# A change to a kernel

A Trainium2 kernel in raw Bass. Each change is traced through the code before it is run; then its result is given, and at the end why.

## The inputs

From the reference program:

~~~python
kernel_name = 'mk_seq_postln_d1_jaxref_r8_70a1f8'
_drawn_inputs = setup_inputs
def setup_inputs(seed: int=0):
    np.random.seed(seed)
    _w = jnp.asarray
    def _L0_attn_setup():
        import jax, jax.numpy as jnp
        import numpy as np
        LN_EPS = 1e-05
        key = jax.random.key(seed)
        ks = jax.random.split(key, 5)
        B, S, E, H = (4, 128, 128, 16)
        sd = E ** (-0.5)
        return {'x': jax.random.normal(ks[0], (B, S, E), jnp.float32), 'Wq': jax.random.normal(ks[1], (E, E), jnp.float32) * sd, 'Wk': jax.random.normal(ks[2], (E, E), jnp.float32) * sd, 'Wv': jax.random.normal(ks[3], (E, E), jnp.float32) * sd, 'bias_table': jax.random.normal(ks[4], (2 * S - 1, H), jnp.float32) * 0.02, 'ln_gamma': jnp.ones((E,), jnp.float32), 'ln_beta': jnp.zeros((E,), jnp.float32)}
    _L0_attn_in = _L0_attn_setup()
    def _L0_ffn_setup():
        import jax, jax.numpy as jnp
        import numpy as np
        B, T, D, FF, E, TOP_K = (8, 256, 128, 512, 8, 2)
        key = jax.random.key(seed)
        kx, kr, k1, k2 = jax.random.split(key, 4)
        x = jax.random.normal(kx, (B, T, D), dtype=jnp.float32)
        Wr = jax.random.normal(kr, (E, D), dtype=jnp.float32) * 0.02
        W1 = jax.random.normal(k1, (E, D, FF), dtype=jnp.float32) * 0.02
        W2 = jax.random.normal(k2, (E, FF, D), dtype=jnp.float32) * 0.02
        return {'x': x, 'Wr': Wr, 'W1': W1, 'W2': W2}
    _L0_ffn_in = _L0_ffn_setup()
    _d = {'L0_attn_x': _L0_attn_in['x'], 'L0_attn_Wq': _L0_attn_in['Wq'], 'L0_attn_Wk': _L0_attn_in['Wk'], 'L0_attn_Wv': _L0_attn_in['Wv'], 'L0_attn_bias_table': _L0_attn_in['bias_table'], 'L0_attn_ln_gamma': _L0_attn_in['ln_gamma'], 'L0_attn_ln_beta': _L0_attn_in['ln_beta'], 'L0_ffn_Wr': _L0_ffn_in['Wr'], 'L0_ffn_W1': _L0_ffn_in['W1'], 'L0_ffn_W2': _L0_ffn_in['W2']}
    _x0 = _d['L0_attn_x']
    _d['L0_attn_x'] = jax.random.normal(jax.random.fold_in(jax.random.key(seed), 1), (2, 1024, 128), dtype=_x0.dtype)
    del _x0
    return _d
def setup_inputs(seed=0):
    import zlib
    import numpy as np
    out = dict(_drawn_inputs(seed))
    spreads = {'L0_attn_ln_gamma': (1.0, 0.2), 'L0_attn_ln_beta': (0.0, 0.1)}
    factors = {}
    for name, (base, spread) in spreads.items():
        noise = np.random.default_rng([zlib.crc32(name.encode()), seed]).standard_normal(out[name].shape)
        drawn = base * np.exp(spread * noise) if base else spread * noise
        out[name] = jnp.asarray(drawn.astype(out[name].dtype))
    for name, factor in factors.items():
        out[name] = (out[name] * factor).astype(out[name].dtype)
    return out
~~~

## The kernel

This version passes the check below. Parts that the changes do not touch are left out, as marked.

~~~python
from contextlib import ExitStack
import numpy as np
import concourse.bass as bass
from concourse import mybir
F32 = mybir.dt.float32
BF16 = mybir.dt.bfloat16
I32 = mybir.dt.int32
U32 = mybir.dt.uint32
ALU = mybir.AluOpType
ACT = mybir.ActivationFunctionType
AX_X = mybir.AxisListType.X
P = 128
B, S, E = 2, 1024, 128
H = 16
D = E // H
N = B * S
NT = N // P
TABLE = 255
SCALE = float(E) ** -0.5
LN_EPS = 1e-5
NE, FF = 8, 512
CHUNK = 2 * N // NE
FC = FF // P
Q_PARTS = [0, 0, 0, 1, 1, 2]
K_PARTS = [0, 1, 2, 0, 1, 0]
ROWS = D * len(Q_PARTS)
MROWS = 3
HROWS = 64
KROWS = ROWS + MROWS
PAIRS = H // 2
HALF = 512
GH = 4
NG = H // GH
KC = S // P
UNITS = B * (S // HALF) * NG
GROUP = 3
TILES = [(c, hh) for c in range(KC) for hh in range(GH)]
GROUPS = [TILES[i:i + GROUP] for i in range(0, len(TILES), GROUP)]
GPU = len(GROUPS)
RING = 4
ITER_UNITS = NG
ITERS = UNITS // ITER_UNITS
GPI = GPU * ITER_UNITS
ST = HALF // P
VW = 32
ROWF = E + 1
UNIT_DMAS = 5
ROUTE_UNIT = 1
ZROWS = 4
V_ITER = 15
CONST_STEPS = 22
SAFE = 36.0
def build(nc, x_rows, x_t, w_qkv_t, bias_toeplitz, bias_last, gamma, beta, wr_t, w1, w2, out):
    ctx = ExitStack()
    with ctx:
        def sb(name, shape, dt=F32):
            return ctx.enter_context(nc.sbuf_tensor(name, shape, dt))
        def psum(name, shape, dt=F32):
            return ctx.enter_context(nc.psum_tensor(name, shape, dt))
        def sem(name):
            return ctx.enter_context(nc.semaphore(name))
        q_op = nc.dram_tensor("q_op", (B, PAIRS, 2, KROWS, S), BF16, kind="Internal").ap()
        k_op = nc.dram_tensor("k_op", (B, PAIRS, 2, KROWS, S), BF16, kind="Internal").ap()
        by_rank = nc.dram_tensor("by_rank", (NE * N, ROWF), F32, kind="Internal").ap()
        by_slot = nc.dram_tensor("by_slot", (2 * N, E), F32, kind="Internal").ap()
# ... lines 66 to 69 left out
        is_safe = sb("is_safe", [1, 1], I32)
        row_max = sb("row_max", [P, GH * KC])
        neg_max = sb("neg_max", [GH * KC, 2, P])
        max_part = sb("max_part", [GH * KC, MROWS, P], BF16)
        xt_sb = sb("xt_sb", [P, N])
        wqkv_sb = sb("wqkv_sb", [P, 3 * E])
        part = [sb(f"part{j}", [P, 2, N], BF16) for j in range(3)]
        resid = sb("resid", [P, 2, HALF])
        v_aug = sb("v_aug", [P, B * KC, H * VW])
        toep = sb("toep", [P, H, 2 * P])
        last_bc = sb("last_bc", [P, E])
        gamma_bc = sb("gamma_bc", [P, E])
        beta_bc = sb("beta_bc", [P, E])
        xb = sb("xb", [P, NT, E])
        wr_sb = sb("wr_sb", [P, NE])
        wr_c = sb("wr_c", [P, NE])
        ident = sb("ident", [P, P])
        ones = sb("ones", [P, P])
        tri = sb("tri", [P, P], BF16)
        ones_bf = sb("ones_bf", [P, P], BF16)
        pad_rows = sb("pad_rows", [B * PAIRS * 2, 2, HALF], BF16)
        zero_fill = sb("zero_fill", [P, ZROWS * ROWF])
        vsum = sb("vsum", [P, B, 3, E])
        ubase = sb("ubase", [P, B, 3, E])
        corr_t = sb("corr_t", [P, B * NG, 2 * P])
        bias_out = sb("bias_out", [P, NT, E])
        q_g = [sb(f"q_g{i}", [P, 2, HALF], BF16) for i in range(2)]
        k_g = [sb(f"k_g{i}", [P, 2, S], BF16) for i in range(2)]
        v_g = [sb(f"v_g{i}", [P, KC, GH * VW]) for i in range(2)]
        probs = sb("probs", [P, RING, GROUP, HALF])
        out_t = [sb(f"out_t{i}", [P, HALF]) for i in range(2)]
# ... lines 101 to 152 left out
        bank = [psum(f"bank{i}", [P, HALF]) for i in range(2)]
# ... lines 154 to 159 left out
        part1_ready = sem("part1_ready")
        resid_ready = sem("resid_ready")
        part2_ready = sem("part2_ready")
        part3_ready = sem("part3_ready")
# ... lines 164 to 177 left out
        v_copied = sem("v_copied")
        vsum_ready = sem("vsum_ready")
        base_ready = sem("base_ready")
        corr_ready = sem("corr_ready")
        corr_copied = sem("corr_copied")
# ... lines 183 to 193 left out
        v_step = sem("v_step")
# ... lines 195 to 232 left out
        SETUP_SLOTS = [scores[i // 3][:, i % 3, :] for i in range(6)] + [bank[0][:], bank[1][:]]
        def settle(engine):
            engine.sem_inc(settled, 1)
        def piece(j, i):
            b, t, th = i // 4, i % 2, i // 2 % 2
            return part[j][:, t, b * S + th * HALF:b * S + (th + 1) * HALF]
        def store_part(engine, b, j):
            for t, op, parts in ((0, q_op, Q_PARTS), (1, k_op, K_PARTS)):
                for i in range(len(parts)):
                    if parts[i] == j:
                        engine.dma_start(op[b, :, :, i * D:(i + 1) * D, :].rearrange("p a d s -> (p a) d s"),
                                         part[j][:, t, b * S:(b + 1) * S]).then_inc(parts_stored[b], 16)
        block = ctx.enter_context(nc.Block())
        @block.sync
        def _(sp):
# ... lines 248 to 251 left out
            sp.dma_start(toep[:], bias_toeplitz).then_inc(aux_loaded[0], 16)
            sp.dma_start(last_bc[:], bias_last.broadcast_to([P, E])).then_inc(aux_loaded[4], 16)
            for j, ready in enumerate((part1_ready, part2_ready, part3_ready)):
                sp.wait_ge(ready, 4)
# ... lines 256 to 261 left out
            with sp.Fori(0, B) as b:
                sp.wait_ge(batch_stored, b + 1)
                settle(sp)
                with sp.Fori(0, S // HALF) as half:
                    for g in range(NG):
                        i = g % 2
                        sp.wait_ge(unit_done, sp.snap(b * (NG * S // HALF) + half * NG + g + 1))
                        qs = bass.ds(half * HALF, HALF)
                        for a in range(2):
# ... lines 271 to 273 left out
                            sp.dma_start(q_g[i][rows, :, :], q_op[bass.ds(b, 1), 2 * g:2 * g + 2, a, :, qs]
                                         .rearrange("o p r s -> r (o p) s")).then_inc(operands_loaded[i], 16)
                        sp.dma_start(v_g[i][:], v_aug[:, bass.ds(b * KC, KC), g * GH * VW:(g + 1) * GH * VW]
                                     ).then_inc(operands_loaded[i], 16)
            with sp.Fori(0, NE // 2) as c2:
# ... lines 279 to 299 left out
        def _(pool):
            steps = [0]
            def step(ins):
                steps[0] += 1
                ins.then_inc(const_step, 1)
# ... lines 305 to 307 left out
            for i, op in enumerate((q_op, k_op)):
                pool.dma_start(op.rearrange("b p a r s -> (b p a) r s")[:, ROWS:KROWS, :]
                               .rearrange("x r (h s) -> x (r h) s", s=HALF),
                               pad_rows[:, i:i + 1, :].broadcast_to([B * PAIRS * 2, MROWS * S // HALF, HALF])
                               ).then_inc(pads_stored, 16)
            step(nc.gpsimd.memset(ones[:], 1.0))
            step(nc.gpsimd.memset(ident[:], 0.0))
            step(nc.gpsimd.memset(ones_bf[:], 1.0))
# ... lines 316 to 324 left out
            va = v_aug[:].rearrange("p c (h w) -> p c h w", w=VW)
            step(nc.gpsimd.memset(va[:, 0:KC, :, D:VW], 0.0))
            step(nc.gpsimd.memset(va[:, KC:, :, D:VW], 0.0))
            pool.wait_ge(const_step, 14)
            step(nc.gpsimd.memset(va[:, :, :, D:D + 1], 1.0))
            step(nc.gpsimd.memset(expo[:], -0.5))
            step(nc.gpsimd.iota(iota8[:], pattern=[[0, ST], [1, NE]], base=0, channel_multiplier=0,
                                allow_small_or_imprecise_dtypes=True))
            step(nc.gpsimd.iota(ids[:], pattern=[[1, 2], [2 * P, NT]], base=0, channel_multiplier=2))
            step(nc.gpsimd.iota(slot_j[:], pattern=[[P, 4 * NE]], base=0, channel_multiplier=1,
                                allow_small_or_imprecise_dtypes=True))
            step(nc.gpsimd.memset(carry[:], 0.0))
            step(nc.gpsimd.memset(carry_bf[:], 0.0))
# ... lines 338 to 346 left out
            pool.dma_start(xb[:], x_rows.rearrange("(t p) d -> p t d", p=P)).then_inc(aux_loaded[1], 16)
            pool.dma_start(gamma_bc[:], gamma.broadcast_to([P, E])).then_inc(aux_loaded[2], 16)
            pool.dma_start(beta_bc[:], beta.broadcast_to([P, E])).then_inc(aux_loaded[3], 16)
            pool.wait_ge(aux_loaded[1], 16)
            pool.wait_ge(aux_loaded[3], 16)
            nc.gpsimd.tensor_tensor(xb[:], xb[:], beta_bc[:].unsqueeze(1).broadcast_to([P, NT, E]), ALU.add
                                    ).then_inc(xb_ready, 1)
            fill = by_rank.rearrange("(p f r) d -> p f (r d)", p=P, r=ZROWS)
            n_fill = fill.shape[1]
            for i in range(2):
                pool.wait_ge(operands_loaded[i], 2 * UNIT_DMAS * 16)
                pool.dma_start(fill[:, i * n_fill // 2:(i + 1) * n_fill // 2, :],
                               zero_fill[:].unsqueeze(1).broadcast_to([P, n_fill // 2, ZROWS * ROWF])
                               ).then_inc(rank_zeroed, 16)
            pool.sem_inc(pay_free, 1)
            g_steps = [0]
            def own(ins, base=0):
                g_steps[0] += 1
                ins.then_inc(g_step, 1)
                pool.wait_ge(g_step, base + g_steps[0])
                settle(pool)
            def inverse_roots(n, base):
                own(nc.gpsimd.tensor_scalar(var_eps[:, 0:n], mv[:, 0:n, 1], LN_EPS, None, ALU.add), base)
                nc.gpsimd.tensor_tensor(rstd[:, 0:n], var_eps[:, 0:n], expo[:, 0:n], ALU.pow).then_inc(rstd_ready, 1)
            G_ITER = 5
# ... lines 372 to 396 left out
            def gather(i):
                for t in range(4):
                    pool.indirect_dma_start(out=xg[i][:, t, :], out_offset=None, in_=by_rank,
                                            in_offset=bass.IndirectOffsetOnAxis(ap=gidx[i][:, t:t + 1], axis=0)
                                            ).then_inc(gathered[i], 16)
            def take_slots(i, c):
                return nc.gpsimd.tensor_copy(slot_to[:, bass.ds(c * 4, 4)].unsqueeze(2), xg[i][:, :, E:E + 1].bitcast(I32))
            def scatter(i, c):
                for t in range(4):
                    pool.indirect_dma_start(out=by_slot, in_=y_g[i][:, t, :], in_offset=None,
                                            out_offset=bass.IndirectOffsetOnAxis(ap=sidx[i][:, t:t + 1], axis=0)
                                            ).then_inc(slots_sent[i], 16)
            def work_off(i, c, base, turned=True, ahead=True):
                if turned:
                    pool.wait_ge(xg_turned, c + 2)
# ... lines 412 to 451 left out
        def _(act):
            act.dma_start(wr_sb[:], wr_t).then_inc(aux_loaded[5], 16)
            for i in range(9):
                if i < 8:
                    act.wait_ge(proj_ready, i + 1)
                    nc.scalar.copy(piece(0, i), SETUP_SLOTS[i]).then_inc(part1_ready, 1)
                if i > 0:
                    act.wait_ge(resid_ready, i)
                    nc.scalar.copy(piece(1, i - 1), resid[:, (i - 1) % 2, :]).then_inc(part2_ready, 1)
            for i in range(4):
                act.wait_ge(v_ready, i + 1)
                nc.scalar.copy(v_aug[:, 4 * i:4 * i + 4, :].rearrange("p c (h w) -> p c h w", w=VW)[:, :, :, 0:D],
                               SETUP_SLOTS[i].rearrange("p (c h d) -> p c h d", c=4, d=D)).then_inc(v_copied, 1)
            for n in range(B * NG):
                act.wait_ge(corr_ready, n + 1)
                nc.scalar.copy(corr_t[:, n, :], bank[n % 2][:, 0:2 * P]).then_inc(corr_copied, 1)
            act.wait_ge(safe_known, 1)
            with act.If(act.value_load(is_safe[:]) == 0):
                act.wait_ge(batch_stored, 2)
                for i in range(2):
                    act.wait_ge(operands_loaded[i], UNIT_DMAS * 16)
                with act.Fori(0, B) as b:
                    for g in range(NG):
                        for a in range(2):
                            rows = slice(a * HROWS, a * HROWS + KROWS)
                            for op, to in ((k_op, max_k), (q_op, max_q)):
                                act.dma_start(to[rows, :, :],
                                              op[bass.ds(b, 1), 2 * g:2 * g + 2, a].rearrange("o p r s -> r (o p) s")
                                              ).then_inc(max_loaded, 16)
                        act.wait_ge(max_split, act.snap(b * NG + g + 1))
                        for j in range(MROWS):
                            act.dma_start(q_op[bass.ds(b, 1), 2 * g:2 * g + 2, :, ROWS + j, :]
                                          .rearrange("o p a (t s) -> (o p a) t s", s=P),
                                          max_part[:, j, :]).then_inc(max_stored, 16)
                        act.wait_ge(max_stored, act.snap(b * (NG * MROWS * 16) + (g + 1) * MROWS * 16))
                    settle(act)
                for i in range(2):
                    for a in range(2):
                        act.dma_start(q_g[i][a * HROWS:a * HROWS + KROWS, :, :],
                                      q_op[0, 2 * i:2 * i + 2, a, :, 0:HALF].rearrange("p r s -> r p s")
                                      ).then_inc(max_loaded, 16)
                act.wait_ge(max_loaded, B * NG * 64 + 64)
            act.sem_inc(maxima_known, 1)
            with act.Fori(0, ITERS) as it:
                for n in range(GPI):
                    size = len(GROUPS[n % GPU])
                    act.wait_ge(scores_ready, act.snap(it * GPI + n + 1))
                    nc.scalar.activation(probs[:, n % RING, 0:size, :], scores[n % 2][:, 0:size, :], ACT.Exp,
                                         scale=SCALE).then_inc(probs_ready, 1)
            act.wait_ge(gap_ready, 1)
            nc.scalar.activation(e_gap[:], gap[:], ACT.Exp).then_inc(e_ready, 1)
            act.wait_ge(const_step, CONST_STEPS)
            nc.scalar.activation(act_spare[:], ones[:, 0:1], ACT.Gelu)
            with act.Fori(0, NE // 2) as c2:
                for i in range(2):
                    for f in range(FC):
                        act.wait_ge(hidden_ready, act.snap(c2 * (2 * FC) + i * FC + f + 1))
                        nc.scalar.activation(h_t[i][:, f, :], SETUP_SLOTS[f], ACT.Gelu).then_inc(gelu_done, 1)
            act.wait_ge(weights_ready, 1)
            for q in range(4):
                act.wait_ge(slots_loaded[q], 16)
                for t in range(ST * q, ST * (q + 1)):
                    ins = nc.scalar.activation(slots[:, t, 0:E], slots[:, t, 0:E], ACT.Identity,
                                               scale=w_pair[:, 0, t:t + 1])
                ins.then_inc(slot0_weighted, 1)
            for q in range(4):
                act.wait_ge(shift_ready, q + 1)
                for t in range(ST * q, ST * (q + 1) if q < 3 else NT - ST // 2):
                    ins = nc.scalar.activation(x1_all[:, t, :], x1_all[:, t, :], ACT.Identity,
                                               bias=shift[:, t:t + 1], scale=rstd[:, t:t + 1])
                ins.then_inc(out_ready, 1)
        @block.tensor
        def _(pe):
            pe.sem_inc(unit_done, 2)
            pe.sem_inc(chunk_done, 2)
            pe.wait_ge(wx_loaded[4], 16)
            def keep_clock_up(n):
                for _ in range(n):
                    nc.tensor.matmul(bank[1][:], ones_bf[:], part[0][:, 0, 0:HALF], start=True, stop=True)
            for i in range(8):
                b, t, th = i // 4, i % 2, i // 2 % 2
                if t == 0:
                    pe.wait_ge(wx_loaded[2 * b + th], 16)
                tok = b * S + th * HALF
                nc.tensor.matmul(SETUP_SLOTS[i], wqkv_sb[:, t * E:(t + 1) * E], xt_sb[:, tok:tok + HALF],
                                 start=True, stop=True).then_inc(proj_ready, 1)
            for i in range(4):
                pe.wait_ge(resid_ready, i + 1)
                for c in range(4):
                    tok = (4 * i + c) * P
                    last = nc.tensor.matmul(SETUP_SLOTS[i][:, c * E:(c + 1) * E], xt_sb[:, tok:tok + P],
                                            wqkv_sb[:, 2 * E:3 * E], start=True, stop=True)
                last.then_inc(v_ready, 1)
            pe.wait_ge(const_step, CONST_STEPS)
            pe.wait_ge(aux_loaded[0], 16)
            pe.wait_ge(aux_loaded[5], 16)
            for b in range(B):
                for g in range(NG):
                    n = b * NG + g
                    if n == 0:
                        pe.wait_ge(resid_ready, 8)
                    if g == 0:
                        pe.wait_ge(v_copied, 2 * (b + 1))
                    if n == NG:
                        pe.wait_ge(bound_ready, 1)
                        nc.tensor.matmul(SETUP_SLOTS[4][0:1, 0:P], bound[:], ident[:], start=True, stop=True
                                         ).then_inc(bound_turned, 1)
                    if n >= 2:
                        pe.wait_ge(corr_copied, n - 1)
                    if n == NG + 2:
                        for bb in range(B):
                            pe.wait_ge(vsum_ready, bb + 1)
                            last = nc.tensor.matmul(SETUP_SLOTS[2 + 3 * bb][:, 0:3 * E], ones[:],
                                                    vsum[:, bb].rearrange("p k e -> p (k e)"), start=True, stop=True)
                        last = nc.tensor.matmul(SETUP_SLOTS[5][:, 3 * E:3 * E + NE], ones[:], wr_sb[:],
                                                start=True, stop=True)
                        last.then_inc(base_ready, 1)
                    for kc, cols in ((KC - 1, slice(0, 2 * P)), (KC - 2, slice(P, 2 * P))):
                        for hh in range(GH):
                            h = GH * g + hh
                            last = nc.tensor.matmul(bank[n % 2][32 * hh:32 * hh + VW, 0:cols.stop - cols.start],
                                                    v_aug[:, b * KC + kc, h * VW:(h + 1) * VW], toep[:, h, cols],
                                                    start=(kc == KC - 1), stop=(kc == KC - 2))
                    last.then_inc(corr_ready, 1)
            for b in range(B):
                pe.wait_ge(corr_copied, NG * (b + 1))
                if b == 1:
                    pe.wait_ge(safe_known, 1)
                for g in range(NG):
                    for st in range(2):
                        last = nc.tensor.transpose(scores[b][:, st, g * P:(g + 1) * P],
                                                   corr_t[:, b * NG + g, st * P:(st + 1) * P], ident[:])
                last.then_inc(corr_turned, 1)
            keep_clock_up(14)
            pe.wait_ge(bias_ready, 2)
            pe.wait_ge(wr_centred, 1)
            def score_group(n, i, k, u):
                if k == 0:
                    pe.wait_ge(operands_loaded[i], u)
                for j, (c, hh) in enumerate(GROUPS[k]):
                    pair, a = hh // 2, hh % 2
                    rows = slice(a * HROWS, (a + 1) * HROWS)
                    last = nc.tensor.matmul(scores[n % 2][:, j, :], k_g[i][rows, pair, c * P:(c + 1) * P],
                                            q_g[i][rows, pair, :], start=True, stop=True)
                last.then_inc(scores_ready, 1)
            def value_group(n, i, k):
                for j, (c, hh) in enumerate(GROUPS[k]):
                    last = nc.tensor.matmul(bank[i][32 * hh:32 * hh + VW, :], v_g[i][:, c, hh * VW:(hh + 1) * VW],
                                            probs[:, n % RING, j, :], start=(c == 0), stop=(c == KC - 1))
                if k == GPU - 1:
                    last.then_inc(unit_done, 1)
            def turn_outputs(u, it, wait):
                i = u % 2
                pe.wait_ge(out_copied, wait)
                for st in range(ST):
                    last = nc.tensor.transpose(bank[i][:, st * P:(st + 1) * P], out_t[i][:, st * P:(st + 1) * P],
                                               ident[:])
                last.then_inc(out_turned, 1)
            def turn_y(it, units_read):
                pe.wait_ge(y_ln_ready, it + 1)
                pe.wait_ge(out_read, units_read + 1)
                for t in range(ST):
                    last = nc.tensor.transpose(bank[0][:, t * P:(t + 1) * P], y_ln[:, t, :], ident[:])
                last.then_inc(y_ln_turned, 1)
            def route_logits(it):
                pe.wait_ge(y_ln_t_copied, it + 1)
                for t in range(ST):
                    last = nc.tensor.matmul(bank[0][:, t * NE:(t + 1) * NE], y_ln_t[:, t * P:(t + 1) * P], wr_c[:],
                                            start=True, stop=True)
                last.then_inc(logits_ready, 1)
            def route_ranks(it):
                pe.wait_ge(mask_ready, it + 1)
                for t in range(ST):
                    o = bank[0][:, t * NE:(t + 1) * NE]
                    nc.tensor.matmul(o, ones_bf[:], carry_bf[:], start=True, stop=False)
                    for s in range(t):
                        nc.tensor.matmul(o, ones_bf[:], mask[:, s, :], start=False, stop=False)
                    last = nc.tensor.matmul(o, tri[:], mask[:, t, :], start=False, stop=True)
                last.then_inc(ranks_ready, 1)
            def unit(u, it, hooks=(), ahead=True):
                i = u % 2
                hooks = dict(hooks)
                for k in range(GPU):
                    n = u * GPU + k
                    pe.wait_ge(probs_ready, it * GPI + n + 1)
                    if k + 2 < GPU:
                        score_group(n + 2, i, k + 2, None)
                    elif ahead:
                        nu = u + 1
                        score_group(n + 2, nu % 2, k + 2 - GPU,
                                    it * (UNIT_DMAS * 16 * 2) + UNIT_DMAS * 16 * (nu // 2 + 1))
                    if k == 0 and not (isinstance(it, int) and it == 0 and u == 0):
                        pe.wait_ge(out_read, it * ITER_UNITS + u)
                        if u == ROUTE_UNIT + 1:
                            pe.wait_ge(ranks_read, it + 1)
                    value_group(n, i, k)
                    if k == 2 and not (isinstance(it, int) and it == 0 and u == 0):
                        turn_outputs((u - 1) % ITER_UNITS, it, it * ITER_UNITS + u)
                    if k in hooks:
                        hooks[k]()
            with pe.If(pe.value_load(is_safe[:]) == 0):
                with pe.Fori(0, B * NG) as n:
                    pe.wait_ge(max_loaded, pe.snap(n * 64 + 64))
                    for j in range(GH * KC):
                        pair, a, st = j // KC // 2, j // KC % 2, j % KC
                        rows = slice(a * HROWS, a * HROWS + ROWS)
                        pe.wait_ge(max_taken, pe.snap(n * (GH * KC) + j + 1))
                        for c in range(2):
                            last = nc.tensor.matmul(scores[j % 2][:, c, :], max_q[rows, pair, st * P:(st + 1) * P],
                                                    max_k[rows, pair, c * HALF:(c + 1) * HALF], start=True, stop=True)
                        last.then_inc(max_scores, 1)
                    pe.wait_ge(max_taken, pe.snap(n * (GH * KC) + GH * KC + 2))
                    nc.tensor.transpose(bank[0][0:GH * KC, 0:P], row_max[:], ident[:]).then_inc(max_turned, 1)
            pe.wait_ge(operands_loaded[0], UNIT_DMAS * 16)
            pe.wait_ge(maxima_known, 1)
            for k in range(2):
                for_k = GROUPS[k]
                for j, (c, hh) in enumerate(for_k):
                    pair, a = hh // 2, hh % 2
                    rows = slice(a * HROWS, (a + 1) * HROWS)
                    last = nc.tensor.matmul(scores[k][:, j, :], k_g[0][rows, pair, c * P:(c + 1) * P],
                                            q_g[0][rows, pair, :], start=True, stop=True)
                last.then_inc(scores_ready, 1)
            unit(0, 0)
# ... lines 676 to 690 left out
            pe.wait_ge(rows_ready, ITERS)
            nc.tensor.matmul(bank[0][:, 0:NE], ones_bf[:], carry_bf[:], start=True, stop=True).then_inc(counts_ready, 1)
            def turn_rows(i, c, n):
                pe.wait_ge(gathered[i], n)
                for t in range(4):
                    last = nc.tensor.transpose(bank[i][:, t * P:(t + 1) * P], xg[i][:, t, 0:E], ident[:])
                last.then_inc(xg_turned, 1)
            def first_product(i, c, n):
                pe.wait_ge(w_loaded[i], n)
                pe.wait_ge(xg_copied, c + 1)
                for f in range(FC):
                    nc.tensor.matmul(SETUP_SLOTS[f], w1_g[i][:, f * P:(f + 1) * P], xg_t[i], start=True, stop=True
                                     ).then_inc(hidden_ready, 1)
            def second_product(i, c, n):
                pe.wait_ge(gelu_done, n)
                for f in range(FC):
                    last = nc.tensor.matmul(SETUP_SLOTS[4], w2_g[i][:, f, :], h_t[i][:, f, :],
                                            start=(f == 0), stop=(f == FC - 1))
                last.then_inc(chunk_done, 1)
            def turn_out(c):
                pe.wait_ge(y_copied, c + 1)
                for t in range(4):
                    last = nc.tensor.transpose(SETUP_SLOTS[5][:, t * P:(t + 1) * P], y_t[:, t * P:(t + 1) * P], ident[:])
                last.then_inc(y_turned, 1)
            def chunk(i, c, last=False):
                if not last:
                    n = 1 - i
                    turn_rows(n, c + 1, c * 32 + (64 + 32 * i))
                    second_product(i, c, c * FC + FC)
                    first_product(n, c + 1, c * 16 + (32 + 16 * i))
                else:
                    second_product(i, c, c * FC + FC)
                turn_out(c)
            pe.wait_ge(slots_known, 1)
            pe.wait_ge(rows_sent, UNITS // NG * 2 * ST * 16)
            keep_clock_up(16)
            turn_rows(0, 0, 64)
            first_product(0, 0, 32)
            with pe.Fori(0, NE // 2 - 1) as c2:
                for i in range(2):
                    chunk(i, pe.snap(c2 * 2 + i))
            chunk(0, NE - 2)
            chunk(1, NE - 1, last=True)
        @block.vector
        def _(dve):
            dve.sem_inc(out_read, 1)
            dve.sem_inc(ranks_read, 1)
            steps = [0]
            def own(ins, base=0):
                steps[0] += 1
                ins.then_inc(v_step, 1)
                dve.wait_ge(v_step, base + steps[0])
            for i in range(9):
                if i < 8:
                    dve.wait_ge(part1_ready, i + 1)
                    if i >= 2:
                        dve.wait_ge(part3_ready, i - 1)
                    nc.vector.tensor_tensor(resid[:, i % 2, :], SETUP_SLOTS[i], piece(0, i), ALU.subtract
                                            ).then_inc(resid_ready, 1)
                if i > 0:
                    dve.wait_ge(part2_ready, i)
                    nc.vector.tensor_tensor(piece(2, i - 1), resid[:, (i - 1) % 2, :], piece(1, i - 1), ALU.subtract
                                            ).then_inc(part3_ready, 1)
            for t in range(2):
                ins = nc.vector.tensor_reduce(qk_max[:, t:t + 1], part[0][:, t, :], AX_X, ALU.max,
                                              apply_absolute_value=True)
            own(ins)
            nc.vector.tensor_tensor(bound[:], qk_max[:, 0:1], qk_max[:, 1:2], ALU.mult).then_inc(bound_ready, 1)
            dve.wait_ge(const_step, CONST_STEPS)
            for b in range(B):
                dve.wait_ge(v_copied, 2 * (b + 1))
                va = v_aug[:, b * KC:(b + 1) * KC, :].rearrange("p c (h w) -> p h w c", w=VW)
                vs = [vsum[:, b, k].rearrange("p (h d) -> p h d", d=D) for k in range(3)]
                own(nc.vector.tensor_reduce(vs[0], va[:, :, 0:D, 0:KC - 2], AX_X, ALU.add))
                own(nc.vector.tensor_tensor(vs[1], vs[0], va[:, :, 0:D, KC - 2], ALU.add))
                nc.vector.tensor_tensor(vs[2], vs[1], va[:, :, 0:D, KC - 1], ALU.add).then_inc(vsum_ready, 1)
            dve.wait_ge(bound_turned, 1)
            own(nc.vector.tensor_reduce(head_bound[:], SETUP_SLOTS[4][0:1, 0:P].rearrange("p (h d) -> p h d", d=D),
                                        AX_X, ALU.add))
            own(nc.vector.tensor_reduce(bound_max[:], head_bound[:], AX_X, ALU.max))
            nc.vector.tensor_scalar(is_safe[:], bound_max[:], SAFE / (SCALE * 1.01), None, ALU.is_le
                                    ).then_inc(safe_known, 1)
            dve.wait_ge(base_ready, 1)
            dve.wait_ge(aux_loaded[4], 16)
            nc.vector.scalar_tensor_tensor(out=wr_c[:], in0=SETUP_SLOTS[5][:, 3 * E:3 * E + NE], scalar=-1.0 / E,
                                           in1=wr_sb[:], op0=ALU.mult, op1=ALU.add).then_inc(wr_centred, 1)
            for b in range(B):
                own(nc.vector.tensor_tensor(ubase[:, b], SETUP_SLOTS[2 + 3 * b][:, 0:3 * E].rearrange("p (k e) -> p k e", k=3),
                                            last_bc[:].unsqueeze(1).broadcast_to([P, 3, E]), ALU.mult))
            for b in range(B):
                ins = nc.vector.tensor_copy(bias_out[:, b * KC + 2:(b + 1) * KC, :],
                                            ubase[:, b, 2:3, :].broadcast_to([P, KC - 2, E]))
            own(ins)
            for b in range(B):
                dve.wait_ge(corr_turned, b + 1)
                nc.vector.tensor_tensor(
                    bias_out[:, b * KC:b * KC + 2, :].rearrange("p t (h d) -> p t h d", d=D),
                    scores[b][:, 0:2, :].rearrange("p t (h w) -> p t h w", w=VW)[:, :, :, 0:D],
                    ubase[:, b, 0:2, :].rearrange("p t (h d) -> p t h d", d=D), ALU.add).then_inc(bias_ready, 1)
            dve.sem_inc(max_taken, 2)
            dve.wait_ge(safe_known, 1)
            with dve.If(dve.value_load(is_safe[:]) == 0):
                with dve.Fori(0, B * NG) as n:
                    for j in range(GH * KC):
                        dve.wait_ge(max_scores, dve.snap(n * (GH * KC) + j + 1))
                        nc.vector.tensor_reduce(row_max[:, j:j + 1], scores[j % 2][:, 0:2, :].rearrange("p c s -> p (c s)"),
                                                AX_X, ALU.max).then_inc(max_taken, 1)
                    dve.wait_ge(max_turned, dve.snap(n + 1))
                    nc.vector.tensor_scalar(neg_max[:, 0, :], bank[0][0:GH * KC, 0:P], -1.0, None, ALU.mult
                                            ).then_inc(max_step, 1)
                    dve.wait_ge(max_step, dve.snap(n * 4 + 1))
                    nc.vector.tensor_copy(max_part[:, 0, :], neg_max[:, 0, :]).then_inc(max_step, 1)
                    dve.wait_ge(max_step, dve.snap(n * 4 + 2))
                    nc.vector.tensor_tensor(neg_max[:, 1, :], neg_max[:, 0, :], max_part[:, 0, :], ALU.subtract
                                            ).then_inc(max_step, 1)
                    dve.wait_ge(max_step, dve.snap(n * 4 + 3))
                    nc.vector.tensor_copy(max_part[:, 1, :], neg_max[:, 1, :]).then_inc(max_step, 1)
                    dve.wait_ge(max_step, dve.snap(n * 4 + 4))
                    nc.vector.tensor_tensor(max_part[:, 2, :], neg_max[:, 1, :], max_part[:, 1, :], ALU.subtract
                                            ).then_inc(max_split, 1)
            def read_unit(u, it):
                i = u % 2
                dve.wait_ge(unit_done, it * ITER_UNITS + u + 3)
                nc.vector.tensor_copy(out_t[i][:], bank[i][:]).then_inc(out_copied, 1)
                dve.wait_ge(out_turned, it * ITER_UNITS + u + 1)
                turned = bank[i][:].rearrange("p (t h w) -> p t h w", t=ST, w=VW)
                own(nc.vector.reciprocal(rden[:], turned[:, :, :, D]), base[0])
                nc.vector.tensor_tensor(
                    attn[:, :, u * GH * D:(u + 1) * GH * D].rearrange("p t (h d) -> p t h d", d=D),
                    turned[:, :, :, 0:D], rden[:].unsqueeze(3).broadcast_to([P, ST, GH, D]), ALU.mult
                ).then_inc(out_read, 1)
            base = [0]
            def statistics(src, n, at=0):
                for t in range(n):
                    ins = nc.vector.bn_stats(stats[:, at + t, :], src(t))
                own(ins, base[0])
                settle(dve)
                for t in range(n):
                    ins = nc.vector.bn_aggr(mv[:, at + t, :], stats[:, at + t, :])
                ins.then_inc(var_ready, 1)
            def normalise(out_ap, src, n, at=0):
                for t in range(n):
                    ins = nc.vector.tensor_scalar(out_ap(t), src(t), mv[:, at + t, 0:1], rstd[:, at + t:at + t + 1],
                                                  ALU.subtract, ALU.mult)
                return ins
            def first_norm(it):
                dve.wait_ge(out_read, it * ITER_UNITS + ITER_UNITS + 1)
                own(nc.vector.tensor_tensor(attn[:], attn[:], bias_out[:, bass.ds(it * ST, ST), :], ALU.add), base[0])
                statistics(lambda t: attn[:, t, :], ST)
                dve.wait_ge(var_ready, it * 2 + 1)
                for t in range(ST):
                    ins = nc.vector.scalar_tensor_tensor(out=y_ln[:, t, :], in0=attn[:, t, :], scalar=mv[:, t, 0:1],
                                                         in1=gamma_bc[:], op0=ALU.subtract, op1=ALU.mult)
                own(ins, base[0])
                dve.wait_ge(rstd_ready, it * 2 + 1)
                for t in range(ST):
                    ins = nc.vector.scalar_tensor_tensor(out=y_ln[:, t, :], in0=y_ln[:, t, :], scalar=rstd[:, t:t + 1],
                                                         in1=xb[:, bass.ds(it * ST + t, 1), :].rearrange("p o e -> p (o e)"),
                                                         op0=ALU.mult, op1=ALU.add)
                ins.then_inc(y_ln_ready, 1)
                dve.wait_ge(y_ln_ready, it + 1)
                statistics(lambda t: y_ln[:, t, :], ST)
            def second_norm(it):
                dve.wait_ge(rstd_ready, it * 2 + 2)
                dve.wait_ge(pay_free, it + 1)
                normalise(lambda t: pay[0][:, t, 0:E], lambda t: y_ln[:, t, :], ST).then_inc(x1_ready, 1)
            def take_turned(it):
                dve.wait_ge(y_ln_turned, it + 1)
                nc.vector.tensor_copy(y_ln_t[:], bank[0][:]).then_inc(y_ln_t_copied, 1)
            def route(it):
                dve.wait_ge(logits_ready, it + 1)
                own(nc.vector.tensor_copy(logits[:], bank[0][:, 0:ST * NE].rearrange("p (t e) -> p t e", e=NE)), base[0])
                settle(dve)
                for t in range(ST):
                    ins = nc.vector.max(top8[:, t, :], logits[:, t, :])
# ... lines 866 to 870 left out
                nc.vector.tensor_tensor(vals[:, :, bass.ds(it * ST, ST)], top8[:, :, 0:2].rearrange("p t k -> p k t"),
                                        rstd[:, 0:ST].unsqueeze(1).broadcast_to([P, 2, ST]), ALU.mult)
                own(nc.vector.tensor_copy(idx_f[:], idx8[:, :, 0:2].rearrange("p t k -> p k t")), base[0])
                for k in range(2):
                    ins = nc.vector.tensor_tensor(onehot[:, k], iota8[:],
                                                  idx_f[:, k].unsqueeze(2).broadcast_to([P, ST, NE]), ALU.is_equal)
                own(ins, base[0])
                nc.vector.tensor_tensor(mask[:], onehot[:, 0], onehot[:, 1], ALU.add).then_inc(mask_ready, 1)
# ... lines 879 to 929 left out
            def copy_rows(i, c):
                dve.wait_ge(xg_turned, c + 1)
                nc.vector.tensor_copy(xg_t[i], bank[i][:]).then_inc(xg_copied, 1)
            def copy_y(i, c, first=False):
                dve.wait_ge(chunk_done, c + 3)
                nc.vector.tensor_copy(y_t, SETUP_SLOTS[4]).then_inc(y_copied, 1)
                dve.wait_ge(y_turned, c + 1)
                if not first:
                    dve.wait_ge(slots_sent[i], c * 32 - 32 * i)
                nc.vector.tensor_copy(y_g[i], SETUP_SLOTS[5].rearrange("p (t d) -> p t d", d=E)).then_inc(y_ready, 1)
            copy_rows(0, 0)
            for c in range(2):
                copy_rows(1 - c, c + 1)
                copy_y(c, c, first=True)
            with dve.Fori(1, NE // 2 - 1) as c2:
                for i in range(2):
# ... lines 946 to 968 left out
_SHAPES = [("out_0_dram", (N, E))]
def kernel(**inputs):
# ... lines 971 to 989 left out
    args = [nc.dram_tensor(n, a.shape, mybir.dt.from_np(a.dtype), kind="ExternalInput").ap() for n, a in arrays.items()]
    out = nc.dram_tensor("out_y", (N, E), F32, kind="ExternalOutput").ap()
# ... lines 992 to 995 left out
~~~

## The check

Each version is built for the chip and then run in the instruction-level simulator with its race detector on. The run must end, and the outputs must be finite and agree with the reference within bounds. A version can fail by a data race, a semaphore race, a deadlock, NaN or inf, wrong values, a read of memory that it has not written, or a refusal by the build. The simulator fills memory that was never written with NaN and refuses most reads of bytes that still belong to an earlier tile.

## Change 1, to the kernel above

~~~diff
--- before.py
+++ after.py
@@ -543,6 +543,8 @@
                                             wqkv_sb[:, 2 * E:3 * E], start=True, stop=True)
                 last.then_inc(v_ready, 1)
             pe.wait_ge(const_step, CONST_STEPS)
+            pe.wait_ge(resid_ready, 8)
+            keep_clock_up(4)
             pe.wait_ge(aux_loaded[0], 16)
             pe.wait_ge(aux_loaded[5], 16)
             for b in range(B):
@@ -558,14 +560,6 @@
                                          ).then_inc(bound_turned, 1)
                     if n >= 2:
                         pe.wait_ge(corr_copied, n - 1)
-                    if n == NG + 2:
-                        for bb in range(B):
-                            pe.wait_ge(vsum_ready, bb + 1)
-                            last = nc.tensor.matmul(SETUP_SLOTS[2 + 3 * bb][:, 0:3 * E], ones[:],
-                                                    vsum[:, bb].rearrange("p k e -> p (k e)"), start=True, stop=True)
-                        last = nc.tensor.matmul(SETUP_SLOTS[5][:, 3 * E:3 * E + NE], ones[:], wr_sb[:],
-                                                start=True, stop=True)
-                        last.then_inc(base_ready, 1)
                     for kc, cols in ((KC - 1, slice(0, 2 * P)), (KC - 2, slice(P, 2 * P))):
                         for hh in range(GH):
                             h = GH * g + hh
@@ -573,6 +567,13 @@
                                                     v_aug[:, b * KC + kc, h * VW:(h + 1) * VW], toep[:, h, cols],
                                                     start=(kc == KC - 1), stop=(kc == KC - 2))
                     last.then_inc(corr_ready, 1)
+            for bb in range(B):
+                pe.wait_ge(vsum_ready, bb + 1)
+                last = nc.tensor.matmul(SETUP_SLOTS[2 + 3 * bb][:, 0:3 * E], ones[:],
+                                        vsum[:, bb].rearrange("p k e -> p (k e)"), start=True, stop=True)
+            last = nc.tensor.matmul(SETUP_SLOTS[5][:, 3 * E:3 * E + NE], ones[:], wr_sb[:],
+                                    start=True, stop=True)
+            last.then_inc(base_ready, 1)
             for b in range(B):
                 pe.wait_ge(corr_copied, NG * (b + 1))
                 if b == 1:
@@ -582,7 +583,7 @@
                         last = nc.tensor.transpose(scores[b][:, st, g * P:(g + 1) * P],
                                                    corr_t[:, b * NG + g, st * P:(st + 1) * P], ident[:])
                 last.then_inc(corr_turned, 1)
-            keep_clock_up(14)
+            keep_clock_up(10)
             pe.wait_ge(bias_ready, 2)
             pe.wait_ge(wr_centred, 1)
             def score_group(n, i, k, u):
@@ -778,15 +779,15 @@
                 own(nc.vector.tensor_tensor(ubase[:, b], SETUP_SLOTS[2 + 3 * b][:, 0:3 * E].rearrange("p (k e) -> p k e", k=3),
                                             last_bc[:].unsqueeze(1).broadcast_to([P, 3, E]), ALU.mult))
             for b in range(B):
-                ins = nc.vector.tensor_copy(bias_out[:, b * KC + 2:(b + 1) * KC, :],
-                                            ubase[:, b, 2:3, :].broadcast_to([P, KC - 2, E]))
-            own(ins)
-            for b in range(B):
                 dve.wait_ge(corr_turned, b + 1)
                 nc.vector.tensor_tensor(
                     bias_out[:, b * KC:b * KC + 2, :].rearrange("p t (h d) -> p t h d", d=D),
                     scores[b][:, 0:2, :].rearrange("p t (h w) -> p t h w", w=VW)[:, :, :, 0:D],
                     ubase[:, b, 0:2, :].rearrange("p t (h d) -> p t h d", d=D), ALU.add).then_inc(bias_ready, 1)
+            for b in range(B):
+                ins = nc.vector.tensor_copy(bias_out[:, b * KC + 2:(b + 1) * KC, :],
+                                            ubase[:, b, 2:3, :].broadcast_to([P, KC - 2, E]))
+            own(ins)
             dve.sem_inc(max_taken, 2)
             dve.wait_ge(safe_known, 1)
             with dve.If(dve.value_load(is_safe[:]) == 0):
~~~

### Trace

1. Hunks in order.
   - (a) PE, after the `const_step` wait: adds `pe.wait_ge(resid_ready, 8)` and `keep_clock_up(4)`. Touches `bank[1]`, `ones_bf`, `part[0]`.
   - (b) PE, correction loop: removes the `n == NG + 2` block. Touches `vsum_ready`, `SETUP_SLOTS[2]`, `SETUP_SLOTS[5]`, `base_ready`.
   - (c) PE, after that loop: re-adds the same block.
   - (d) PE: `keep_clock_up(14)` becomes 10, on `bank[1]`.
   - (e) DVE: the `bias_out` tail copies and their `own(ins)` move behind the two `bias_ready` additions.

2. Constants. H=16 and GH=4 give NG=4; B=2, so n runs 0..7 and the old block stood at n=6. `SETUP_SLOTS` 0..2 are the banks of `scores[0]`, 3..5 those of `scores[1]`, 6 is `bank[0]` and 7 is `bank[1]`. A [P, 512] fp32 slot is 2 KiB, one bank.

3. Hunk (a), operands. `keep_clock_up` is defined at the top of the PE block, so the name exists. It multiplies `ones_bf` [128,128] BF16 by `part[0][:, 0, 0:HALF]` [128,512] BF16 into one fp32 bank, which is legal. `ones_bf` is filled by `step(nc.gpsimd.memset(ones_bf[:], 1.0))`, counted in `const_step`, and PE has just waited for `CONST_STEPS`. Columns 0..511 of `part[0][:, 0]` are piece(0, 0), written by ACT with `part1_ready`. DVE waits `part1_ready, i + 1` before its i-th subtraction, so `resid_ready` 8 stands behind all eight ACT copies. No NaN memory is read.

4. Hunk (a), bank. Could `bank[1]` still be in use? It is slot 7, the projection of i=7. Its readers are the ACT copy (`part1_ready` 8) and the DVE subtraction (`resid_ready` 8). The new wait requires 8; without it, the earlier waits reach only `resid_ready` 4. That new line orders both readers ahead of the dummy matmuls.

5. Hunk (a), what comes after. Correction n=1 writes `bank[1]`, partitions 32*hh to 32*hh+31, starting with `start=(kc == KC - 1)`. The Trainium skill's page on PSUM says such a first matmul clears the bits over the bank in the quadrants written and overwrites, so the dummy sums in columns 0..255 vanish. The second pass adds into 0..127 after that. ACT copies only `[:, 0:2 * P]`, all overwritten in four quadrants. The TensorE page says matmuls start and complete in program order, so the dummies land before n=1.

6. Hunk (a), blocking. Does `resid_ready` 8 depend on anything PE does later? At i=7 DVE needs `part1_ready` 8 and its own `part3_ready` 6. ACT needs `proj_ready` 8, issued by PE before this point, and `resid_ready` i for `part2_ready`. No step in that chain needs a correction matmul. The count of 8 is the final total, so no later increment can disturb the wait.

7. Hunks (b) and (c), operand readiness. First trip bb=0: `vsum_ready` 1; second: 2. DVE posts these after `v_copied` 2 and 4, which ACT posts from `v_ready`, all issued before the correction loop. `wr_sb` has its wait on `aux_loaded[5]`; `ones` is in `const_step`. The block's own waits travelled with it.

8. Slots at the new place. Slot 2 last held V for i=2; ACT read it with `v_copied` 3, and PE waited for 4 at b=1, g=0. Slot 5 last held projection 5, covered by `resid_ready` 8. The `wr_sb` product goes to columns 384..391 of slot 5; its `start=True` clears bits, not data, so columns 0..383 keep the vsum product. `base_ready` rides on that last matmul, and completion in order covers both products.

9. Question: do transposes of `corr_t`, now close behind, collide with DVE's reads of slots 2 and 5? They write `scores[b][:, st, ...]` with st 0 or 1, thus slots 0, 1, 3, 4. Different banks. Slot 4 holds the turned bound, read by DVE for `head_bound`; for b=1 PE waits `safe_known` 1, posted after that read and two `own` waits. Slots 0, 1 and 3 last held V tiles, covered by `v_copied` 4. Nothing left unordered.

10. Cycle check. DVE now meets `base_ready` only after PE finishes n=7. PE at n=6 and 7 needs `corr_copied` 5 and 6, from ACT, whose copy loop waits only on `corr_ready`. `bound_turned` comes at n=4 from `bound_ready`, which DVE posts before the vsum work. Next PE needs `safe_known`, which DVE posts before it waits for `base_ready`. Neither engine waits on something behind itself.

11. Hunk (d). The dummies come after `corr_copied` 8, required at b=1, so ACT has read both banks. Their bank is next restarted by `value_group` with `start=(c == 0)`. Only the count differs.

12. Hunk (e), inputs. The additions read `ubase[:, b, 0:2]`, and each ubase write is an `own(...)` that waits on `v_step`; the removed wait between them and the additions guarded only the tail copies. `corr_turned` 1 then 2 precede the PSUM reads. The additions write tiles b*8 and b*8+1, the copies b*8+2 to b*8+7: disjoint.

13. Hunk (e), consumers. Does somebody take `bias_ready` 2 to mean the tail is ready? Printed, PE uses it before score groups overwrite `scores`; those addition reads are complete by then, and the slot 2 and 5 reads precede them. `bias_out` itself is read by DVE in `first_norm`, after `own(ins)`. That `own` counts the b=1 copy; the PSUM page calls VectorE's queue strict FIFO, and `first_norm` comes only behind many further waits. For tiles 0 and 1, the additions reach DVE again through `bias_ready` 2 → PE units → `out_read`. The number of `own` calls before the loop is unchanged, so the `base + steps[0]` arithmetic keeps its totals. Lines in `route` and `work_off` are left out; the verdict does not rest on them.

14. Weighing. Every moved block kept its waits, and the slots stay in separate banks. The riskiest new access is the early dummy write into `bank[1]`, ordered by `pe.wait_ge(resid_ready, 8)` just above it. No fault was found, so the forecast is that the check will be passed.

Verdict before the run: it passes the check (chance of passing: 95 in 100).

### Result

The version passed the check.

## Why change 1 passed

A near version failed with a data race:

~~~text
PsumBankConflict: PSUM bank conflict (core 0): PE WRITE(scores0) and the earlier DVE READ(scores0) both use PSUM bank 2, partitions 0-31, and nothing orders them: the earlier instruction is DVE instruction #30 and engine PE is only synchronized with DVE instructions through #25.
Prior Instruction I-2610 : DVE TensorTensor out=[dt.float32@ubase_set:[[768, 128], [1, 384]]] in=[dt.float32@scores0_set+1024:[[1536, 128], [1, 384]], dt.float32@last_bc_set:[[128, 128], [0, 3], [1, 128]]] op=AluOpType.mult  update:S[v_step]++1
[cut]
~~~

From that version to this one:

~~~diff
--- before.py
+++ after.py
@@ -568,11 +568,11 @@
                                                     start=(kc == KC - 1), stop=(kc == KC - 2))
                     last.then_inc(corr_ready, 1)
-                for bb in range(B):
-                    pe.wait_ge(vsum_ready, bb + 1)
-                    last = nc.tensor.matmul(SETUP_SLOTS[2 + 3 * bb][:, 0:3 * E], ones[:],
-                                            vsum[:, bb].rearrange("p k e -> p (k e)"), start=True, stop=True)
-                last = nc.tensor.matmul(SETUP_SLOTS[5][:, 3 * E:3 * E + NE], ones[:], wr_sb[:],
-                                        start=True, stop=True)
-                last.then_inc(base_ready, 1)
+            for bb in range(B):
+                pe.wait_ge(vsum_ready, bb + 1)
+                last = nc.tensor.matmul(SETUP_SLOTS[2 + 3 * bb][:, 0:3 * E], ones[:],
+                                        vsum[:, bb].rearrange("p k e -> p (k e)"), start=True, stop=True)
+            last = nc.tensor.matmul(SETUP_SLOTS[5][:, 3 * E:3 * E + NE], ones[:], wr_sb[:],
+                                    start=True, stop=True)
+            last.then_inc(base_ready, 1)
             for b in range(B):
                 pe.wait_ge(corr_copied, NG * (b + 1))
~~~

The easiest place to break is the loop level of the block that ends in `last.then_inc(base_ready, 1)`. Here it stands behind the whole correction loop, so PE writes `SETUP_SLOTS[2]` and `SETUP_SLOTS[5]` with these products once. DVE's one `dve.wait_ge(base_ready, 1)` then covers both. The next writer of slot 2 in the printed code, a score group, sits behind `pe.wait_ge(bias_ready, 2)`. DVE posts that after the `ubase` products, each closed by `own(...)`.

In the near version the block is indented into `for b in range(B):`, so it runs twice. The first run lets DVE past `base_ready` 1. The second run's waits on `vsum_ready` 1 and 2 are already met, and no wait on PE covers the `ubase` reads.

The message fits. Counting DVE's compute instructions, the second `vs[2]` addition is #25 and the first `ubase` product is #30. That product reads `scores0_set+1024`, which is slot 2, bank 2. The part of the message shown does not print the PE instruction. In the printed code only the second run's write for bb=0 fits: the first run comes before `base_ready` 1, and the score groups wait for `bias_ready` 2, which is posted after #30.

The rule is in the message, and the Trainium skill's PSUM page agrees: two engines on one bank and quadrant need an order. On a chip neither version was run.

The trace in hindsight. The forecast was right. Step 8 decided it, with step 13's "the slot 2 and 5 reads precede them": the slots are free when the block writes them, and the reads end before the score groups. The trace does not say outright that the block runs once, which is what the near version breaks, but step 7 describes just two trips, bb=0 and bb=1. The result settles, for the simulator, the early dummy writes into `bank[1]` and the reordered `bias_out` writes. Step 13 sets aside the left-out lines in `route` and `work_off`. Step 2's map of slots to banks leans on the declaration of `scores`, which is also left out; the message's `scores0_set+1024` in bank 2 agrees with it.

To carry over. When a PE block that writes PSUM is moved out of an `if` in a loop, count how often it now runs, and check that each run waits for the reads of the run before.
